# A change to a kernel

A Trainium2 kernel in raw Bass. Each change is traced through the code before it is run; then its result is given, and at the end why.

## The inputs

From the reference program:

~~~python
kernel_name = 'mk_conv_seq_d1_conv_nhwc768_1b4fcf'
_drawn_inputs = setup_inputs
def setup_inputs(seed: int = 0):
    np.random.seed(seed)
    _w = jnp.asarray
    def _rec_inputs():
        import jax
        import jax.numpy as jnp
        _gk = jax.random.key(seed)
        x = -4.65e-05 + 0.9999 * jax.random.normal(jax.random.fold_in(_gk, 1), (4, 128, 128, 768), jnp.float32)
        return x
    x = _rec_inputs()
    def _L0_conv_setup():
        import jax, jax.numpy as jnp
        import numpy as np
        HIDDEN = 768
        NUM_BLOCKS = 8
        BLOCK = HIDDEN // NUM_BLOCKS
        FACTOR = 1
        LAMBDA = 0.01
        SCALE = 0.02
        def _softshrink(v, lam):
            return jnp.sign(v) * jnp.maximum(jnp.abs(v) - lam, 0.0)
        key = jax.random.key(seed)
        k0, k1, k2, k3, k4 = jax.random.split(key, 5)
        B, H, W, C = (4, 128, 128, HIDDEN)
        x = jax.random.normal(k0, (B, H, W, C), dtype=jnp.float32)
        w1 = SCALE * jax.random.normal(k1, (2, NUM_BLOCKS, BLOCK, BLOCK * FACTOR), dtype=jnp.float32)
        b1 = SCALE * jax.random.normal(k2, (2, NUM_BLOCKS, BLOCK * FACTOR), dtype=jnp.float32)
        w2 = SCALE * jax.random.normal(k3, (2, NUM_BLOCKS, BLOCK * FACTOR, BLOCK), dtype=jnp.float32)
        b2 = SCALE * jax.random.normal(k4, (2, NUM_BLOCKS, BLOCK), dtype=jnp.float32)
        return {'x': x, 'w1': w1, 'b1': b1, 'w2': w2, 'b2': b2}
    _L0_conv_all = _L0_conv_setup()
    _L0_conv_in = {k: v for k, v in _L0_conv_all.items() if k in ('w1', 'b1', 'w2', 'b2', )}
    del _L0_conv_all
    return {
        "x": x,
        "L0_conv_w1": _L0_conv_in["w1"],
        "L0_conv_b1": _L0_conv_in["b1"],
        "L0_conv_w2": _L0_conv_in["w2"],
        "L0_conv_b2": _L0_conv_in["b2"],
    }
def setup_inputs(seed=0):
    import zlib
    import numpy as np
    out = dict(_drawn_inputs(seed))
    spreads = {}
    factors = {'L0_conv_b1': 8.0}
    for name, (base, spread) in spreads.items():
        noise = np.random.default_rng([zlib.crc32(name.encode()), seed]).standard_normal(out[name].shape)
        drawn = base * np.exp(spread * noise) if base else spread * noise
        out[name] = jnp.asarray(drawn.astype(out[name].dtype))
    for name, factor in factors.items():
        out[name] = (out[name] * factor).astype(out[name].dtype)
    return out
~~~

## The kernel

This version passes the check below. Parts that the changes do not touch are left out, as marked.

~~~python
from contextlib import ExitStack
import numpy as np
import concourse.bass as bass
from concourse import mybir
F32 = mybir.dt.float32
F32R = mybir.dt.float32r
ALU = mybir.AluOpType
ACT = mybir.ActivationFunctionType
IMAGES, SIZE, HIDDEN, BLOCKS = 4, 128, 768, 8
BLOCK = HIDDEN // BLOCKS
UNITS = IMAGES * BLOCKS
HALF = SIZE // 2
LAMBDA = 0.01
FW_EVEN, FW_ODD, FH, IH, IH_FIRST, FLIP_RE, FLIP_IM, IW_COS, IW_SIN = (slice(SIZE * i, SIZE * (i + 1)) for i in range(9))
GROUPS = [(1, 2, 3, 4), (0, None, HALF, None)] + [tuple(range(k, k + 4)) for k in range(5, HALF - 3, 4)]
GROUPS += [(HALF - 3, HALF - 2, HALF - 1, None)]
NS = len(GROUPS)
REAL = 1
PITCH = SIZE + 4
TILE_ROWS = 3 * SIZE // 4
MIDDLE = TILE_ROWS // 2
THIRD = BLOCK // 3
SPREAD = SIZE // 4
A_ROWS = 4
NA = TILE_ROWS // A_ROWS
CHUNK = 4
NQ = BLOCK // CHUNK
RING = 4
BATCH = 2
F_SLOTS = [(0, HALF + 1), (HALF + 1, SIZE)]
PIECES = [(1, 11), (12, 23), (24, 35), (36, 47)]
NP = len(PIECES)
FOLD_ROWS = 6
NFOLD = 2 * NP
A_ORDER = [g for t in range(NP) for b in range(3) for g in ((t, b), (2 * NP - 1 - t, b))]
def group_rows(t, b):
    if t < NP:
        return [12 * t + 3 * i + b for i in range(A_ROWS)]
    return [j if j < TILE_ROWS else MIDDLE for j in (12 * t + 3 * i + 3 - b for i in range(A_ROWS))]
# ... lines 40 to 45 left out
def image_row(j):
    return 4 * (j // 3) + (0, 1, 3)[j % 3]
# ... lines 48 to 55 left out
def sum_rows(b):
    own = [image_row(j) for j in range(TILE_ROWS)]
    spread = [4 * i + 2 for i in range(SPREAD)]
    last = spread[SPREAD // 2:]
    if b == 0:
        last = last[-1:] + last[:-1]
    return spread[:SPREAD // 2] + own + last
EARLY = 18
INNER = (48, 81)
SEGMENTS = [(0, 0, BLOCK, 0, 0), (0, BLOCK, SIZE, 1, 0), (1, 0, HALF, 1, SIZE - BLOCK), (1, HALF, SIZE, 0, 0),
            (2, 0, BLOCK - HALF, 0, HALF), (2, BLOCK - HALF, SIZE, 1, 0)]
W2_COLUMNS = [tile * 2 * BLOCK for tile, *_ in SEGMENTS]
NEGATED = [(BLOCK, SIZE, 0), (0, HALF, 2 * BLOCK), (BLOCK - HALF, HALF, 4 * BLOCK), (HALF, SIZE, 4 * BLOCK)]
# ... lines 69 to 91 left out
    parts = [even * scale, odd * scale, fh[slot_rows()], ih[:, sum_rows(1)], ih[:, sum_rows(0)], (np.eye(SIZE) + flip) / 2, (np.eye(SIZE) - flip) / 2,
             iw_cos * scale, iw_sin * scale]
    return np.concatenate(parts, axis=1).astype(np.float32)
def fourier_mlp(nc, x, w1, b1, w2, b2, dft, out):
    with ExitStack() as ctx:
        def sb(name, shape, dtype=F32):
            return ctx.enter_context(nc.sbuf_tensor(name, shape, dtype))
        def sem(name):
            return ctx.enter_context(nc.semaphore(name))
        xs = [sb(f"x{i}", [SIZE, TILE_ROWS, SIZE]) for i in range(2)]
        spectrum = sb("spectrum", [SIZE, SIZE * PITCH])
        U = spectrum[:, :].rearrange("p (s j) -> p s j", j=PITCH)
        whole = [sb(f"whole{i}", [SIZE, 2, SIZE, 2]) for i in range(2)]
# ... lines 105 to 110 left out
        sums_high, sums_low = (sb(f"sums_{x}", [SIZE, RING, SIZE, CHUNK], F32R) for x in ("high", "low"))
# ... lines 112 to 120 left out
        LOW_ROW = 32
# ... lines 122 to 126 left out
        psum = ctx.enter_context(nc.psum_tensor("psum", [SIZE, 8, 512], F32))
        def bank(i, p=SIZE, n=512):
            return psum[0:p, i, 0:n]
        E_BANKS, F_BANKS = 3, [0, 1, 7]
        AHEAD = 2
        def bank_a(at):
            return bank(2 + at if at < AHEAD else 4 + at % 4)
        def banks_b(s):
            return 6 if s == 1 else 0
        def bank_b(s, k):
            return bank(banks_b(s) + k // 2)[:, (k % 2) * 2 * BLOCK:(k % 2 + 1) * 2 * BLOCK]
        def both_b(s):
            return psum[:, banks_b(s):banks_b(s) + 2, 0:4 * BLOCK].rearrange("p y (i o) -> p i y o", i=2)
# ... lines 140 to 144 left out
        def rows_d(s):
            return 8 if None not in GROUPS[s] else 6
        def parts_d(s):
            return bank_d(s).rearrange("p q c -> p c q")[:, :, 0:rows_d(s)]
        bank_flip = bank(0, SIZE, 2 * BLOCK).rearrange("p (k c) -> p k c", k=2)
        def bank_e(q):
            return bank(4 + q % E_BANKS).rearrange("p (c h) -> p h c", h=SIZE)
        def bank_f(q):
            return bank(F_BANKS[q % len(F_BANKS)] if q < NQ - 1 else 0).rearrange("p (h c) -> p h c", c=CHUNK)
        def spread_sums(q):
            first = bank_f(q)[:, 0]
            return bass.AP(first.tensor, first.offset, [first.ap[0], [(SIZE - SPREAD // 2) * CHUNK, 2], [CHUNK, SPREAD // 2], [1, CHUNK]])
        def spread_part(t, q):
            b, c = divmod(q * CHUNK, THIRD)
            second = (MIDDLE, MIDDLE + 2, MIDDLE + 1)[b]
            first = t[:, b, BLOCK + c:BLOCK + c + CHUNK]
            return bass.AP(first.tensor, first.offset, [first.ap[0], [(second - b) * SIZE, 2], [3 * SIZE, SPREAD // 2], [1, CHUNK]])
        x_loaded = [[sem(f"x_loaded{i}_{p}") for p in range(NP)] for i in range(2)]
        half_set, x_halved = sem("half_set"), sem("x_halved")
# ... lines 164 to 166 left out
        W_LOADS = 7 + 3 * len(SEGMENTS) + 3
        W_SIGNS = 2 + len(NEGATED)
# ... lines 169 to 172 left out
        middle_done = sem("middle_done")
        u_zeroed = sem("u_zeroed")
        early_gathered, first_halved = sem("early_gathered"), sem("first_halved")
        whole_gathered, halved_gathered = sem("whole_gathered"), sem("halved_gathered")
        a_done, evens_copied, odds_copied = sem("a_done"), sem("evens_copied"), sem("odds_copied")
        b_done, b_copied = sem("b_done"), sem("b_copied")
        c_done, relu_done = sem("c_done"), sem("relu_done")
        d_done, excess_done, shrunk = sem("d_done"), sem("excess_done"), sem("shrunk")
        b2_split, seeded = sem("b2_split"), sem("seeded")
        flip_done, flip_copied = sem("flip_done"), sem("flip_copied")
        e_done, high_copied, low_copied = sem("e_done"), sem("high_copied"), sem("low_copied")
        f_done, f_added = sem("f_done"), sem("f_added")
        pool_steps, dve_sums = sem("pool_steps"), sem("dve_sums")
        unfold_even, unfolded = sem("unfold_even"), sem("unfolded")
        block = ctx.enter_context(nc.Block())
        PAIRS = UNITS // 2
        UNROLL = 2
        PER_IMAGE = BLOCKS // 2
        def channels(m, par):
            return bass.ds((m % PER_IMAGE) * (2 * BLOCK) + par * BLOCK, BLOCK)
        def pixels(t, m, par):
            return t[m // PER_IMAGE].rearrange("h w c -> w h c")[:, :, channels(m, par)]
        def mirrored(t, lo, hi):
            return t[:, TILE_ROWS - hi:TILE_ROWS - lo + 1, :][:, ::-1, :]
# ... lines 197 to 213 left out
        TRANSFERS = [14] + [12] * (NP - 1)
        def columns(s):
            return [k for k, kw in enumerate(GROUPS[s]) if kw is not None]
        def first_parts(lo, hi):
            j = 2 + 2 * GROUPS[0][0]
            return U[:, lo:hi, j:j + 8].rearrange("p s (y c r) -> p c y s r", y=2, c=2)
        def pairs(s):
            return 1 if GROUPS[s][1] is None else 2
        def evict_views(g):
            (t, b), (own, spread) = g, group_slots(*g)
            j = 2 if t < NP else 4
            third = U[b * THIRD:(b + 1) * THIRD, spread:spread + A_ROWS, j:j + SIZE]
            if g == (2 * NP - 1, 0):
                return U[0:BLOCK, own:own + A_ROWS - 1, j:j + SIZE], U[0:BLOCK, HALF:HALF + 1, 2:SIZE + 2], third
            return U[0:BLOCK, own:own + A_ROWS, j:j + SIZE], third
        @block.sync
        def _(sp):
# ... lines 231 to 233 left out
            def load_w(m, par):
                blk = (m % PER_IMAGE) * 2 + par
                def put(dst, src):
                    sp.dma_start(dst, src).then_inc(w_loaded[par], 16)
                put(w1_whole[par][0:BLOCK], w1[:, blk].rearrange("r i o -> i r o"))
                for t, lo, rows in ((w1_whole, BLOCK, slice(HALF, BLOCK)), (w1_halved, 0, slice(0, HALF)),
# ... lines 240 to 277 left out
            for par in range(2):
                for p in range(NP):
                    sp.wait_ge(x_stored[par][p], PAIRS * (16 * TRANSFERS[p]))
        @block.gpsimd
        def _(pool):
            def fold(m, par):
                t = xs[par]
                steps = (m * 2 + par - 1) * (2 * NFOLD)
                for i in range(NFOLD):
                    lo, hi = max(i * FOLD_ROWS, 1), i * FOLD_ROWS + (FOLD_ROWS - 1)
                    if i % 2 == 0:
                        pool.wait_ge(x_loaded[par][i // 2], (m + 1) * (16 * TRANSFERS[i // 2]))
                    up, down, twice = t[:, lo:hi + 1, :], mirrored(t, lo, hi), doubled[:, 0:hi + 1 - lo]
                    if i > 0:
                        pool.wait_ge(x_folded[par], m * NFOLD + i)
                    else:
                        ends, odd, twice_odd = t[:, 0:MIDDLE + 1:MIDDLE, 0:BLOCK], t[:, MIDDLE, BLOCK:], doubled[:, FOLD_ROWS - 1, BLOCK:]
                        pool.tensor_tensor(ends, ends, ends, ALU.add)
                        pool.tensor_tensor(twice_odd, odd, odd, ALU.add)
                        pool.tensor_tensor(t[:, 0, BLOCK:], t[:, 0, BLOCK:], odd, ALU.add)
                    pool.tensor_tensor(twice, down, down, ALU.add).then_inc(pool_steps, 1)
                    pool.tensor_tensor(up, up, down, ALU.add).then_inc(pool_steps, 1)
                    pool.wait_ge(pool_steps, steps + 2 * (i + 1))
                    if i == 0:
                        pool.tensor_tensor(odd, t[:, 0, BLOCK:], twice_odd, ALU.subtract)
                    pool.tensor_tensor(down, up, twice, ALU.subtract).then_inc(x_folded[par], 1)
            def halve(n, par):
                part = xs[par][:, :, BLOCK:]
                pool.wait_ge(a_done, n * NA + NA)
                pool.tensor_tensor(part, part, half[:, :].unsqueeze(2).broadcast_to([SIZE, TILE_ROWS, THIRD]),
                                   ALU.mult).then_inc(x_halved, 1)
            pool.memset(half[:, :], 0.5).then_inc(half_set, 1)
            pool.wait_ge(half_set, 1)
            halve(0, 0)
            fold(0, 1)
            with pool.Fori(1, PAIRS) as m:
                for par in range(2):
                    pool.wait_ge(x_folded[1 - par], (m + par) * NFOLD)
                    halve(m * 2 + par - 1, 1 - par)
                    fold(m, par)
            halve(UNITS - 1, 1)
        @block.scalar
        def _(act):
            def gather(s):
                w, h, first = whole[s % 2], halved[s % 2], GROUPS[s][0]
                if s == REAL:
                    re, im = (U[:, :, j:j + 2].rearrange("p s k -> p k s") for j in (2, SIZE + 2))
                    act.activation(w[0:BLOCK, :, :, 0], re[0:BLOCK], ACT.Copy)
                    act.activation(w[BLOCK:SIZE, :, :, 0], im[HALF:BLOCK], ACT.Copy).then_inc(whole_gathered, 1)
                    act.activation(h[0:HALF, :, 0], im[0:HALF, 0], ACT.Copy)
                    act.activation(h[HALF:SIZE, :, 0], im[0:HALF, 1], ACT.Copy).then_inc(halved_gathered, 1)
                    return
                j = 2 + 2 * first
                if s == 0:
                    parts = first_parts(*INNER)
                    act.activation(w[0:BLOCK, :, slice(*INNER)], parts[0:BLOCK, 0], ACT.Copy)
                    act.activation(w[BLOCK:SIZE, :, slice(*INNER)], parts[HALF:BLOCK, 1], ACT.Copy).then_inc(whole_gathered, 1)
                    return
                if GROUPS[s][3] is None:
                    act.activation(w[0:BLOCK, 0], U[0:BLOCK, :, j:j + 2], ACT.Copy)
                    act.activation(w[BLOCK:SIZE, 0], U[HALF:BLOCK, :, j + 2:j + 4], ACT.Copy)
                    act.activation(w[0:BLOCK, 1, :, 0], U[0:BLOCK, :, j + 4], ACT.Copy)
                    act.activation(w[BLOCK:SIZE, 1, :, 0], U[HALF:BLOCK, :, j + 5], ACT.Copy).then_inc(whole_gathered, 1)
                    act.activation(h[0:HALF], U[0:HALF, :, j + 2:j + 4], ACT.Copy)
                    act.activation(h[HALF:SIZE, :, 0], U[0:HALF, :, j + 5], ACT.Copy).then_inc(halved_gathered, 1)
                    return
                parts = U[:, :, j:j + 8].rearrange("p s (y c r) -> p c y s r", y=2, c=2)
                act.activation(w[0:BLOCK], parts[0:BLOCK, 0], ACT.Copy)
                act.activation(w[BLOCK:SIZE], parts[HALF:BLOCK, 1], ACT.Copy).then_inc(whole_gathered, 1)
                act.activation(h[0:HALF], parts[0:HALF, 1, 0], ACT.Copy)
                act.activation(h[HALF:SIZE], parts[0:HALF, 1, 1], ACT.Copy).then_inc(halved_gathered, 1)
            def forward(n):
                for at in range(0, NA, 2):
                    act.wait_ge(a_done, n * NA + (at + 1))
                    src = bank_a(at).rearrange("p (s j) -> p s j", s=A_ROWS)
                    rows, third = evict_views(A_ORDER[at])
                    act.activation(rows, src[0:BLOCK], ACT.Copy)
                    act.activation(third, src[BLOCK:], ACT.Copy).then_inc(evens_copied, 1)
            def layers(m, par, n):
                act.wait_ge(u_zeroed, n + 2)
                act.wait_ge(evens_copied, n * (NA // 2) + NA // 2)
                act.wait_ge(odds_copied, n * (NA // 2) + NA // 2)
                gather(0)
                act.wait_ge(w_loaded[par], (m + 1) * W_LOADS * 16)
                for s in range(NS + 2):
                    if s + 1 < NS:
                        if s >= 1:
                            act.wait_ge(b_done, n * NS + s)
                        gather(s + 1)
                    for stage in ("sums", "tiles") if s < NS else ("tiles", "sums"):
                        if stage == "sums" and s >= 2:
                            t = s - 2
                            act.wait_ge(d_done, n * NS + (t + 1))
                            if t >= 1:
                                act.wait_ge(shrunk, n * NS + t)
                            act.activation(excess[:, :, 0:rows_d(t)], parts_d(t), ACT.Relu,
                                           bias=over[:, 0:1]).then_inc(excess_done, 1)
                        if stage == "tiles" and 1 <= s <= NS:
                            t = s - 1
                            act.wait_ge(c_done, n * NS + (t + 1))
                            tiles = hidden[t % 2]
                            act.activation(tiles[:, 0, 0:pairs(t)], bank_c[:, 0, 0:pairs(t)], ACT.Relu,
                                           bias=b1t[par][:, 0:1]).then_inc(relu_done, 1)
                            k = pairs(t) if None not in GROUPS[t] else 1
                            act.activation(tiles[:, 1, 0:k], bank_c[:, 1, 0:k], ACT.Relu,
                                           bias=b1t[par][:, 2:3]).then_inc(relu_done, 1)
                act.wait_ge(flip_done, n + 1)
                act.activation(U[:, 0:BLOCK, SIZE + 2:].rearrange("p c k -> p k c"), bank_flip,
                               ACT.Copy).then_inc(flip_copied, 1)
            def inverse(n):
                for q in range(NQ):
                    act.wait_ge(e_done, n * NQ + (q + 1))
                    act.activation(sums_high[:, q % RING], bank_e(q), ACT.Copy).then_inc(high_copied, 1)
            with act.Fori(0, PAIRS // UNROLL) as loop:
                for unit in range(2 * UNROLL):
                    m, par = loop * UNROLL + unit // 2, unit % 2
                    n = m * 2 + par
                    forward(n)
                    layers(m, par, n)
                    inverse(n)
        @block.vector
        def _(dve):
            dve.memset(over[:, :], -LAMBDA).then_inc(padding_set, 1)
# ... lines 401 to 408 left out
            dve.wait_ge(iw_split, 1)
            dve.tensor_tensor(iw_low[:, :, :], iw, iw_high[:, :, :], ALU.subtract).then_inc(iw_split, 1)
            t = xs[0]
            for i, (lo, hi) in enumerate(PIECES):
                up, down = t[:, lo:hi + 1, :], mirrored(t, lo, hi)
                dve.wait_ge(x_loaded[0][i], 16 * TRANSFERS[i])
                if i == 0:
                    ends, odd = t[:, 0:MIDDLE + 1:MIDDLE, 0:BLOCK], t[:, MIDDLE, BLOCK:]
                    dve.tensor_tensor(ends, ends, ends, ALU.add)
                    dve.tensor_tensor(t[:, 0, BLOCK:], t[:, 0, BLOCK:], odd, ALU.add)
                dve.tensor_tensor(up, up, down, ALU.add).then_inc(dve_sums, 1)
                dve.wait_ge(dve_sums, i + 1)
                if i == 0:
                    dve.scalar_tensor_tensor(odd, odd, -2.0, t[:, 0, BLOCK:], op0=ALU.mult, op1=ALU.add)
                dve.scalar_tensor_tensor(down, down, -2.0, up, op0=ALU.mult, op1=ALU.add).then_inc(x_folded[0], 2)
            dve.memset(U[0:BLOCK, HALF + 1:SIZE, 2:4], 0.0).then_inc(u_zeroed, 1)
            def unfold_step(n, par, k):
                x_unit, (lo, hi) = xs[par], PIECES[k // 2]
                up, down = x_unit[:, lo:hi + 1, :], mirrored(x_unit, lo, hi)
                if k == 0:
                    dve.wait_ge(f_added, n * NQ + NQ)
                even, odd = x_unit[:, 0, BLOCK:], x_unit[:, MIDDLE, BLOCK:]
                if k % 2 == 0:
                    if k == 0:
                        dve.tensor_tensor(even, even, odd, ALU.add)
                    dve.tensor_tensor(up, up, down, ALU.add).then_inc(unfold_even, 1)
                else:
                    dve.wait_ge(unfold_even, n * NP + (k // 2 + 1))
                    if k == 1:
                        dve.scalar_tensor_tensor(odd, odd, -2.0, even, op0=ALU.mult, op1=ALU.add)
                    dve.scalar_tensor_tensor(down, down, -2.0, up, op0=ALU.mult, op1=ALU.add).then_inc(unfolded, 1)
            def prepare_step(m, par, k):
                n = m * 2 + par
                if k == 0:
                    dve.wait_ge(w_loaded[par], (m + 1) * W_LOADS * 16)
                if k < 2:
                    part = (w1_whole[par][BLOCK:SIZE, 0], w1_halved[par][:, 0])[k]
                    dve.tensor_scalar(part, part, -1.0, None, ALU.mult).then_inc(w_negated, 1)
                elif k < W_SIGNS:
                    lo, hi, col = NEGATED[k - 2]
                    part = w2t[par][lo:hi, col:col + BLOCK]
                    dve.tensor_scalar(part, part, -1.0, None, ALU.mult).then_inc(w_negated, 1)
                elif k == W_SIGNS:
                    dve.tensor_copy(b2_parts[0:1, :], b2t[par][0:1, :]).then_inc(b2_split, 1)
                elif k == W_SIGNS + 1:
                    dve.tensor_copy(b2_high[LOW_ROW:, :], b2t[par][LOW_ROW:, :]).then_inc(b2_split, 1)
                else:
                    dve.wait_ge(b2_split, n * 3 + 2)
                    dve.tensor_tensor(b2_parts[LOW_ROW:LOW_ROW + 1, :], b2t[par][LOW_ROW:, :], b2_high[LOW_ROW:, :],
                                      ALU.subtract).then_inc(b2_split, 1)
            PREPARE = W_SIGNS + 3
            def forward(n):
                dve.memset(U[0:BLOCK, 0:HALF + 1, SIZE + 2:SIZE + 4], 0.0).then_inc(u_zeroed, 1)
                for at in range(1, NA, 2):
                    dve.wait_ge(a_done, n * NA + (at + 1))
                    src = bank_a(at).rearrange("p (s j) -> p s j", s=A_ROWS)
                    views = evict_views(A_ORDER[at])
                    if len(views) == 3:
                        dve.tensor_copy(views[0], src[0:BLOCK, 0:A_ROWS - 1])
                        dve.tensor_copy(views[1], src[0:BLOCK, A_ROWS - 1:])
                    else:
                        dve.tensor_copy(views[0], src[0:BLOCK])
                    dve.tensor_copy(views[-1], src[BLOCK:]).then_inc(odds_copied, 1)
                    if at in (EARLY - 1, EARLY + 1):
                        dve.wait_ge(evens_copied, n * (NA // 2) + EARLY // 2)
                        dve.wait_ge(odds_copied, n * (NA // 2) + EARLY // 2)
                        lo, hi = (0, INNER[0]) if at < EARLY else (INNER[1], SIZE)
                        parts = first_parts(lo, hi)
                        dve.tensor_copy(whole[0][0:BLOCK, :, lo:hi], parts[0:BLOCK, 0])
                        dve.tensor_copy(whole[0][BLOCK:SIZE, :, lo:hi], parts[HALF:BLOCK, 1]).then_inc(early_gathered, 1)
                        for y in range(2):
                            dve.tensor_copy(halved[0][y * HALF:(y + 1) * HALF, lo:hi], parts[0:HALF, 1, y])
                dve.wait_ge(evens_copied, n * (NA // 2) + NA // 2)
                dve.wait_ge(odds_copied, n * (NA // 2) + NA // 2)
                parts = first_parts(*INNER)
                dve.tensor_copy(halved[0][0:HALF, slice(*INNER)], parts[0:HALF, 1, 0])
                dve.tensor_copy(halved[0][HALF:SIZE, slice(*INNER)], parts[0:HALF, 1, 1]).then_inc(first_halved, 1)
            def layers(m, par, n, first, last):
                for s in range(NS + 2):
                    if s < NS:
                        k = pairs(s)
                        dve.wait_ge(b_done, n * NS + (s + 1))
                        dve.tensor_copy(mixed[s % 2][:, 0:k], both_b(s)[:, 0:k]).then_inc(b_copied, 1)
                    for stage in ("sums", "tiles") if s < NS else ("tiles", "sums"):
                        if stage == "sums" and s >= 2:
                            t, rows = s - 2, rows_d(s - 2)
                            j = 2 + 2 * GROUPS[t][0]
                            dst = real_kw[:, :, :] if t == REAL else U[:, 0:BLOCK, j:j + rows]
                            dve.wait_ge(excess_done, n * NS + (t + 1))
                            dve.scalar_tensor_tensor(dst, parts_d(t), LAMBDA, excess[:, :, 0:rows], op0=ALU.add,
                                                     op1=ALU.min).then_inc(shrunk, 1)
                        if stage == "tiles" and 1 <= s <= NS:
                            t = s - 1
                            dve.wait_ge(c_done, n * NS + (t + 1))
                            dve.tensor_scalar(middle[t % 2][:, 0:pairs(t)], middle_c[:, 0:pairs(t)], b1t[par][:, 1:2], 0.0,
                                              ALU.add, ALU.max).then_inc(middle_done, 1)
                    if 2 <= s < NS:
                        k = rows_d(s) // 2
                        dve.wait_ge(shrunk, n * NS + (s - 1))
                        dve.tensor_copy(bank_d(s).rearrange("p (k r) c -> p k r c", r=2)[:, 0:k],
                                        b2_rows[par][:, :, :].unsqueeze(1).broadcast_to([SIZE, k, 2, BLOCK])).then_inc(seeded, 1)
                    if s < 2 * NP and not first:
                        unfold_step(n - 1, 1 - par, s)
                    if 2 * NP <= s < 2 * NP + PREPARE and not last:
                        prepare_step(m + par, 1 - par, s - 2 * NP)
            def inverse(par, n):
                x_unit = xs[par]
                for batch in range(0, NQ + BATCH, BATCH):
                    for q in range(batch, batch + BATCH):
                        if q < NQ:
                            dve.wait_ge(high_copied, n * NQ + (q + 1))
                            dve.tensor_tensor(sums_low[:, q % RING], bank_e(q), sums_high[:, q % RING],
                                              ALU.subtract).then_inc(low_copied, 1)
                    for q in range(batch - BATCH, batch):
                        if q >= 0:
                            dve.wait_ge(f_done, n * NQ + (q + 1))
                            part = x_unit[:, :, q * CHUNK:(q + 1) * CHUNK]
                            dve.scalar_tensor_tensor(part, part, 0.5, bank_f(q)[:, SPREAD // 2:SIZE - SPREAD // 2], op0=ALU.mult, op1=ALU.add)
                            part = spread_part(x_unit, q)
                            if q == 0:
                                dve.wait_ge(x_halved, n + 1)
                            dve.tensor_tensor(part, part, spread_sums(q), ALU.add).then_inc(f_added, 1)
            def turn(loop, first=False, last=False):
                for unit in range(2 * UNROLL):
                    m, par = loop * UNROLL + unit // 2, unit % 2
                    n = m * 2 + par
                    forward(n)
                    layers(m, par, n, first and unit == 0, last and unit == 2 * UNROLL - 1)
                    inverse(par, n)
            for k in range(PREPARE):
                prepare_step(0, 0, k)
            turn(0, first=True)
            with dve.Fori(1, PAIRS // UNROLL - 1) as loop:
                turn(loop)
            turn(PAIRS // UNROLL - 1, last=True)
            for k in range(2 * NP):
                unfold_step(UNITS - 1, 1, k)
        @block.tensor
        def _(pe):
            def mat(columns):
                return mats[:, columns]
            def stage_a(m, par, n, first, end):
                for at, g in list(enumerate(A_ORDER))[first:end]:
                    if at % (NA // NP) == 0:
                        pe.wait_ge(x_folded[par], m * NFOLD + 2 * (at // (NA // NP) + 1))
                    if at >= AHEAD + 4:
                        pe.wait_ge(odds_copied if at % 2 else evens_copied, n * (NA // 2) + (at // 2 - 1))
                    if at == 3:
                        pe.wait_ge(f_added, n * NQ)
                    for i, j in enumerate(group_rows(*g)):
                        last = pe.matmul(bank_a(at)[:, i * SIZE:(i + 1) * SIZE], xs[par][:, j, :],
                                         mat(FW_EVEN if g[0] < NP else FW_ODD), start=True, stop=True)
                        if j == MIDDLE:
                            last = pe.matmul(bank_a(at)[0:BLOCK, i * SIZE:(i + 1) * SIZE], xs[par][:, j, 0:BLOCK],
                                             mat(FW_EVEN), start=True, stop=True)
                    last.then_inc(a_done, 1)
            def stage_b_whole(par, n, s):
                if s == 0:
                    pe.wait_ge(w_negated, (n + 1) * W_SIGNS)
                    pe.wait_ge(f_added, n * NQ)
                    pe.wait_ge(early_gathered, n * 2 + 2)
                elif s >= 2:
                    pe.wait_ge(b_copied, n * NS + (s if s > 2 else 1))
                pe.wait_ge(whole_gathered, n * NS + (s + 1))
                for k in columns(s):
                    pe.matmul(bank_b(s, k), whole[s % 2][:, k // 2, :, k % 2], w1_whole[par][:, :, :].rearrange("p r o -> p (r o)"),
                              start=k % 2 == 0, stop=False, skip_group_check=True)
            def stage_b_halved(par, n, s):
# ... lines 577 to 580 left out
                for i in range(2):
                    for y in range(2):
                        if i + 2 * y in columns(s):
                            rows = slice(y * HALF, (y + 1) * HALF)
                            last = pe.matmul(bank_b(s, i + 2 * y), halved[s % 2][rows, :, i],
                                             w1_halved[par][rows, :, :].rearrange("p r o -> p (r o)"),
                                             start=False, stop=True, skip_group_check=True)
                last.then_inc(b_done, 1)
            def stage_c(n, s):
                pe.wait_ge(b_copied, n * NS + (s + 1))
                if s >= 1:
                    pe.wait_ge(relu_done, n * (2 * NS) + 2 * s)
                    pe.wait_ge(middle_done, n * NS + s)
                for i in range(pairs(s)):
                    flat = mixed[s % 2][:, i].rearrange("p y o -> p (y o)")
                    out = [bank_c[:, 0, i], middle_c[:, i], bank_c[:, 1, i]]
                    for tile in range(3 if i + 2 in columns(s) else 2):
                        last = pe.matmul(out[tile], flat[:, tile * SIZE:(tile + 1) * SIZE], mat(FH), start=True, stop=True)
                last.then_inc(c_done, 1)
            def sums_d(s, k):
                return bank_d(s)[:, 2 * k:2 * k + 2]
# ... lines 602 to 619 left out
            def stage_d_middle(par, n, s):
                pe.wait_ge(middle_done, n * NS + (s + 1))
                for i in range(2):
                    for y in range(2):
                        if i + 2 * y in columns(s):
                            rows = slice(y * HALF, (y + 1) * HALF)
                            last = pe.matmul(sums_d(s, i + 2 * y), middle[s % 2][rows, i], w2_tile(par, rows, 1),
                                             start=False, stop=True, skip_group_check=True)
                last.then_inc(d_done, 1)
            def flip(n):
                pe.wait_ge(b_copied, n * NS + NS)
                pe.wait_ge(shrunk, n * NS + (REAL + 1))
                pe.matmul(bank_flip, mat(FLIP_RE), real_kw[:, :, 0::4].rearrange("p c k -> p k c"), start=True, stop=False)
                pe.matmul(bank_flip, mat(FLIP_IM), real_kw[:, :, 1::4].rearrange("p c k -> p k c"), start=False, stop=True).then_inc(flip_done, 1)
            def stage_e(n, q):
                if q == 0:
                    pe.wait_ge(shrunk, n * NS + NS)
                    pe.wait_ge(flip_copied, n + 1)
                if q >= E_BANKS:
                    pe.wait_ge(low_copied, n * NQ + (q - E_BANKS + 1))
                for i in range(CHUNK):
                    last = pe.matmul(bank_e(q)[:, :, i], U[:, q * CHUNK + i, 4:], mat(IH_FIRST if q * CHUNK < THIRD else IH), start=True, stop=True)
                last.then_inc(e_done, 1)
            def stage_f(n, q):
                pe.wait_ge(low_copied, n * NQ + (q + 1))
                if q == NQ - 1:
                    pe.wait_ge(f_added, n * NQ + (NQ - 2))
                elif q >= len(F_BANKS):
                    pe.wait_ge(f_added, n * NQ + (q - len(F_BANKS) + 1))
                for j, (lo, hi) in enumerate(F_SLOTS):
                    high, low, out = sums_high[:, q % RING, lo:hi], sums_low[:, q % RING, lo:hi], bank_f(q)[:, lo:hi]
                    pe.matmul(out, iw_high[:, j], high, start=True, stop=False)
                    pe.matmul(out, iw_high[:, j], low, start=False, stop=False)
                    last = pe.matmul(out, iw_low[:, j], high, start=False, stop=True)
                last.then_inc(f_done, 1)
            def layers(par, n):
                for s in range(NS + 2):
                    if s < NS:
                        stage_b_whole(par, n, s)
                    if s == NS:
                        flip(n)
                        stage_c(n, NS - 1)
                    if s >= 2:
                        stage_d_outer(par, n, s - 2)
                        stage_d_middle(par, n, s - 2)
                    if s < NS:
                        stage_b_halved(par, n, s)
                    if 1 <= s < NS:
                        stage_c(n, s - 1)
            def inverse(n):
                for batch in range(0, NQ + BATCH, BATCH):
                    for q in range(batch, batch + BATCH):
                        if q < NQ:
                            stage_e(n, q)
                    for q in range(batch - BATCH, batch):
                        if q >= 0:
                            stage_f(n, q)
            pe.wait_ge(iw_split, 2)
            pe.wait_ge(mats_loaded, 16)
            pe.wait_ge(padding_set, 5)
            with pe.Fori(0, PAIRS // UNROLL) as loop:
                for unit in range(2 * UNROLL):
                    m, par = loop * UNROLL + unit // 2, unit % 2
                    n = m * 2 + par
                    stage_a(m, par, n, AHEAD if unit else 0, NA)
                    layers(par, n)
                    if unit + 1 < 2 * UNROLL:
                        stage_a(m + par, 1 - par, n + 1, 0, AHEAD)
                    inverse(n)
INPUTS = ["x", "L0_conv_w1", "L0_conv_b1", "L0_conv_w2", "L0_conv_b2"]
def kernel(**inputs):
    import concourse.bacc as bacc
    from concourse.bass_utils import run_bass_kernel_spmd
    nc = bacc.Bacc("TRN2", target_bir_lowering=False, num_devices=1, dynamic_dma_scratch_size=1024)
    arrays = {name: np.ascontiguousarray(inputs[name]) for name in INPUTS}
    arrays["dft"] = constants()
    args = [nc.dram_tensor(name, a.shape, F32, kind="ExternalInput").ap() for name, a in arrays.items()]
    out = nc.dram_tensor("out", arrays["x"].shape, F32, kind="ExternalOutput").ap()
    fourier_mlp(nc, *args, out)
    result = run_bass_kernel_spmd(nc, [arrays], core_ids=[0])
    return result.results[0]["out"]
~~~

## The check

Each version is built for the chip and then run in the instruction-level simulator with its race detector on. The run must end, and the outputs must be finite and agree with the reference within bounds. A version can fail by a data race, a semaphore race, a deadlock, NaN or inf, wrong values, a read of memory that it has not written, or a refusal by the build. The simulator fills memory that was never written with NaN and refuses most reads of bytes that still belong to an earlier tile. The race detector takes semaphore waits and drains, with what follows from them, as order. Queue order serves between TensorE's matmuls and transposes, except in the row-tile case below; on another engine it does not order a compute instruction's write after an earlier compute instruction's read, whatever the distance. It also counts as data races, when nothing orders them, two engines on one PSUM bank and 32-partition quadrant, reads included; two matmuls from different row tiles of one tiling mode into one bank and quadrant; and two Pool instructions in which different Q7 cores both read or both write the same 16 partitions, the cores being counted from each operand's start partition. A wait on an engine's compute instruction covers its earlier compute instructions. Most reads of SBUF or PSUM bytes last written under another tensor's name are refused, padding included.

## Change 1, to the kernel above

~~~diff
--- before.py
+++ after.py
@@ -27,6 +27,8 @@
 NQ = BLOCK // CHUNK
 RING = 4
 BATCH = 2
+LATE = 2
+NF = NQ - LATE
 F_SLOTS = [(0, HALF + 1), (HALF + 1, SIZE)]
 PIECES = [(1, 11), (12, 23), (24, 35), (36, 47)]
 NP = len(PIECES)
@@ -60,6 +62,8 @@
     if b == 0:
         last = last[-1:] + last[:-1]
     return spread[:SPREAD // 2] + own + last
+A_ACT = [at for at in range(NA) if at % 2 == 0 or at == NA - 3]
+A_DVE = [at for at in range(NA) if at not in A_ACT]
 EARLY = 18
 INNER = (48, 81)
 SEGMENTS = [(0, 0, BLOCK, 0, 0), (0, BLOCK, SIZE, 1, 0), (1, 0, HALF, 1, SIZE - BLOCK), (1, HALF, SIZE, 0, 0),
@@ -130,7 +134,7 @@
         E_BANKS, F_BANKS = 3, [0, 1, 7]
         AHEAD = 2
         def bank_a(at):
-            return bank(2 + at if at < AHEAD else 4 + at % 4)
+            return bank(2 + at if at < AHEAD else 4 + (at + 1) % 4)
         def banks_b(s):
             return 6 if s == 1 else 0
         def bank_b(s, k):
@@ -150,7 +154,7 @@
         def bank_e(q):
             return bank(4 + q % E_BANKS).rearrange("p (c h) -> p h c", h=SIZE)
         def bank_f(q):
-            return bank(F_BANKS[q % len(F_BANKS)] if q < NQ - 1 else 0).rearrange("p (h c) -> p h c", c=CHUNK)
+            return bank(F_BANKS[q % len(F_BANKS)] if q < NF else 2 + q - NF).rearrange("p (h c) -> p h c", c=CHUNK)
         def spread_sums(q):
             first = bank_f(q)[:, 0]
             return bass.AP(first.tensor, first.offset, [first.ap[0], [(SIZE - SPREAD // 2) * CHUNK, 2], [CHUNK, SPREAD // 2], [1, CHUNK]])
@@ -174,14 +178,14 @@
         u_zeroed = sem("u_zeroed")
         early_gathered, first_halved = sem("early_gathered"), sem("first_halved")
         whole_gathered, halved_gathered = sem("whole_gathered"), sem("halved_gathered")
-        a_done, evens_copied, odds_copied = sem("a_done"), sem("evens_copied"), sem("odds_copied")
+        a_done, act_copied, dve_copied = sem("a_done"), sem("act_copied"), sem("dve_copied")
         b_done, b_copied = sem("b_done"), sem("b_copied")
         c_done, relu_done = sem("c_done"), sem("relu_done")
         d_done, excess_done, shrunk = sem("d_done"), sem("excess_done"), sem("shrunk")
         b2_split, seeded = sem("b2_split"), sem("seeded")
         flip_done, flip_copied = sem("flip_done"), sem("flip_copied")
         e_done, high_copied, low_copied = sem("e_done"), sem("high_copied"), sem("low_copied")
-        f_done, f_added = sem("f_done"), sem("f_added")
+        f_done, f_added, f_late_added = sem("f_done"), sem("f_added"), sem("f_late_added")
         pool_steps, dve_sums = sem("pool_steps"), sem("dve_sums")
         unfold_even, unfolded = sem("unfold_even"), sem("unfolded")
         block = ctx.enter_context(nc.Block())
@@ -329,9 +333,7 @@
                     return
                 j = 2 + 2 * first
                 if s == 0:
-                    parts = first_parts(*INNER)
-                    act.activation(w[0:BLOCK, :, slice(*INNER)], parts[0:BLOCK, 0], ACT.Copy)
-                    act.activation(w[BLOCK:SIZE, :, slice(*INNER)], parts[HALF:BLOCK, 1], ACT.Copy).then_inc(whole_gathered, 1)
+                    act.activation(w[0:BLOCK, :, slice(*INNER)], first_parts(*INNER)[0:BLOCK, 0], ACT.Copy).then_inc(whole_gathered, 1)
                     return
                 if GROUPS[s][3] is None:
                     act.activation(w[0:BLOCK, 0], U[0:BLOCK, :, j:j + 2], ACT.Copy)
@@ -347,16 +349,16 @@
                 act.activation(h[0:HALF], parts[0:HALF, 1, 0], ACT.Copy)
                 act.activation(h[HALF:SIZE], parts[0:HALF, 1, 1], ACT.Copy).then_inc(halved_gathered, 1)
             def forward(n):
-                for at in range(0, NA, 2):
+                for at in A_ACT:
                     act.wait_ge(a_done, n * NA + (at + 1))
                     src = bank_a(at).rearrange("p (s j) -> p s j", s=A_ROWS)
                     rows, third = evict_views(A_ORDER[at])
                     act.activation(rows, src[0:BLOCK], ACT.Copy)
-                    act.activation(third, src[BLOCK:], ACT.Copy).then_inc(evens_copied, 1)
+                    act.activation(third, src[BLOCK:], ACT.Copy).then_inc(act_copied, 1)
             def layers(m, par, n):
                 act.wait_ge(u_zeroed, n + 2)
-                act.wait_ge(evens_copied, n * (NA // 2) + NA // 2)
-                act.wait_ge(odds_copied, n * (NA // 2) + NA // 2)
+                act.wait_ge(act_copied, (n + 1) * len(A_ACT))
+                act.wait_ge(dve_copied, (n + 1) * len(A_DVE))
                 gather(0)
                 act.wait_ge(w_loaded[par], (m + 1) * W_LOADS * 16)
                 for s in range(NS + 2):
@@ -388,13 +390,20 @@
                 for q in range(NQ):
                     act.wait_ge(e_done, n * NQ + (q + 1))
                     act.activation(sums_high[:, q % RING], bank_e(q), ACT.Copy).then_inc(high_copied, 1)
-            with act.Fori(0, PAIRS // UNROLL) as loop:
+            def body(loop, unit, last=False):
+                m, par = loop * UNROLL + (unit + 1) // 2, (unit + 1) % 2
+                n = m * 2 + par
+                inverse(n - 1)
+                forward(n)
+                layers(m, par, n)
+            forward(0)
+            layers(0, 0, 0)
+            with act.Fori(0, PAIRS // UNROLL - 1) as loop:
                 for unit in range(2 * UNROLL):
-                    m, par = loop * UNROLL + unit // 2, unit % 2
-                    n = m * 2 + par
-                    forward(n)
-                    layers(m, par, n)
-                    inverse(n)
+                    body(loop, unit)
+            for unit in range(2 * UNROLL - 1):
+                body(PAIRS // UNROLL - 1, unit, last=unit == 2 * UNROLL - 2)
+            inverse(UNITS - 1)
         @block.vector
         def _(dve):
             dve.memset(over[:, :], -LAMBDA).then_inc(padding_set, 1)
@@ -426,7 +435,8 @@
                 x_unit, (lo, hi) = xs[par], PIECES[k // 2]
                 up, down = x_unit[:, lo:hi + 1, :], mirrored(x_unit, lo, hi)
                 if k == 0:
-                    dve.wait_ge(f_added, n * NQ + NQ)
+                    dve.wait_ge(f_added, n * NF + NF)
+                    dve.wait_ge(f_late_added, n * LATE + LATE)
                 even, odd = x_unit[:, 0, BLOCK:], x_unit[:, MIDDLE, BLOCK:]
                 if k % 2 == 0:
                     if k == 0:
@@ -459,7 +469,7 @@
             PREPARE = W_SIGNS + 3
             def forward(n):
                 dve.memset(U[0:BLOCK, 0:HALF + 1, SIZE + 2:SIZE + 4], 0.0).then_inc(u_zeroed, 1)
-                for at in range(1, NA, 2):
+                for at in A_DVE:
                     dve.wait_ge(a_done, n * NA + (at + 1))
                     src = bank_a(at).rearrange("p (s j) -> p s j", s=A_ROWS)
                     views = evict_views(A_ORDER[at])
@@ -468,19 +478,20 @@
                         dve.tensor_copy(views[1], src[0:BLOCK, A_ROWS - 1:])
                     else:
                         dve.tensor_copy(views[0], src[0:BLOCK])
-                    dve.tensor_copy(views[-1], src[BLOCK:]).then_inc(odds_copied, 1)
+                    dve.tensor_copy(views[-1], src[BLOCK:]).then_inc(dve_copied, 1)
                     if at in (EARLY - 1, EARLY + 1):
-                        dve.wait_ge(evens_copied, n * (NA // 2) + EARLY // 2)
-                        dve.wait_ge(odds_copied, n * (NA // 2) + EARLY // 2)
+                        dve.wait_ge(act_copied, n * len(A_ACT) + EARLY // 2)
+                        dve.wait_ge(dve_copied, n * len(A_DVE) + EARLY // 2)
                         lo, hi = (0, INNER[0]) if at < EARLY else (INNER[1], SIZE)
                         parts = first_parts(lo, hi)
                         dve.tensor_copy(whole[0][0:BLOCK, :, lo:hi], parts[0:BLOCK, 0])
                         dve.tensor_copy(whole[0][BLOCK:SIZE, :, lo:hi], parts[HALF:BLOCK, 1]).then_inc(early_gathered, 1)
                         for y in range(2):
                             dve.tensor_copy(halved[0][y * HALF:(y + 1) * HALF, lo:hi], parts[0:HALF, 1, y])
-                dve.wait_ge(evens_copied, n * (NA // 2) + NA // 2)
-                dve.wait_ge(odds_copied, n * (NA // 2) + NA // 2)
+                dve.wait_ge(act_copied, (n + 1) * len(A_ACT))
+                dve.wait_ge(dve_copied, (n + 1) * len(A_DVE))
                 parts = first_parts(*INNER)
+                dve.tensor_copy(whole[0][BLOCK:SIZE, :, slice(*INNER)], parts[HALF:BLOCK, 1]).then_inc(early_gathered, 1)
                 dve.tensor_copy(halved[0][0:HALF, slice(*INNER)], parts[0:HALF, 1, 0])
                 dve.tensor_copy(halved[0][HALF:SIZE, slice(*INNER)], parts[0:HALF, 1, 1]).then_inc(first_halved, 1)
             def layers(m, par, n, first, last):
@@ -511,50 +522,65 @@
                         unfold_step(n - 1, 1 - par, s)
                     if 2 * NP <= s < 2 * NP + PREPARE and not last:
                         prepare_step(m + par, 1 - par, s - 2 * NP)
+            def add(par, n, q):
+                x_unit = xs[par]
+                dve.wait_ge(f_done, n * NQ + (q + 1))
+                part = x_unit[:, :, q * CHUNK:(q + 1) * CHUNK]
+                dve.scalar_tensor_tensor(part, part, 0.5, bank_f(q)[:, SPREAD // 2:SIZE - SPREAD // 2], op0=ALU.mult, op1=ALU.add)
+                part = spread_part(x_unit, q)
+                if q == 0:
+                    dve.wait_ge(x_halved, n + 1)
+                dve.tensor_tensor(part, part, spread_sums(q), ALU.add).then_inc(f_added if q < NF else f_late_added, 1)
             def inverse(par, n):
-                x_unit = xs[par]
-                for batch in range(0, NQ + BATCH, BATCH):
+                for batch in range(0, NQ, BATCH):
                     for q in range(batch, batch + BATCH):
-                        if q < NQ:
-                            dve.wait_ge(high_copied, n * NQ + (q + 1))
-                            dve.tensor_tensor(sums_low[:, q % RING], bank_e(q), sums_high[:, q % RING],
-                                              ALU.subtract).then_inc(low_copied, 1)
+                        dve.wait_ge(high_copied, n * NQ + (q + 1))
+                        dve.tensor_tensor(sums_low[:, q % RING], bank_e(q), sums_high[:, q % RING],
+                                          ALU.subtract).then_inc(low_copied, 1)
                     for q in range(batch - BATCH, batch):
                         if q >= 0:
-                            dve.wait_ge(f_done, n * NQ + (q + 1))
-                            part = x_unit[:, :, q * CHUNK:(q + 1) * CHUNK]
-                            dve.scalar_tensor_tensor(part, part, 0.5, bank_f(q)[:, SPREAD // 2:SIZE - SPREAD // 2], op0=ALU.mult, op1=ALU.add)
-                            part = spread_part(x_unit, q)
-                            if q == 0:
-                                dve.wait_ge(x_halved, n + 1)
-                            dve.tensor_tensor(part, part, spread_sums(q), ALU.add).then_inc(f_added, 1)
-            def turn(loop, first=False, last=False):
-                for unit in range(2 * UNROLL):
-                    m, par = loop * UNROLL + unit // 2, unit % 2
-                    n = m * 2 + par
-                    forward(n)
-                    layers(m, par, n, first and unit == 0, last and unit == 2 * UNROLL - 1)
-                    inverse(par, n)
+                            add(par, n, q)
+            def forward_next(n, m, par):
+                forward(n)
+                for q in range(NF, NQ):
+                    add(1 - par, n - 1, q)
+            def body(loop, unit, last=False):
+                m, par = loop * UNROLL + (unit + 1) // 2, (unit + 1) % 2
+                n = m * 2 + par
+                inverse(1 - par, n - 1)
+                forward_next(n, m, par)
+                layers(m, par, n, False, last)
             for k in range(PREPARE):
                 prepare_step(0, 0, k)
-            turn(0, first=True)
-            with dve.Fori(1, PAIRS // UNROLL - 1) as loop:
-                turn(loop)
-            turn(PAIRS // UNROLL - 1, last=True)
+            forward(0)
+            layers(0, 0, 0, True, False)
+            with dve.Fori(0, PAIRS // UNROLL - 1) as loop:
+                for unit in range(2 * UNROLL):
+                    body(loop, unit)
+            for unit in range(2 * UNROLL - 1):
+                body(PAIRS // UNROLL - 1, unit, last=unit == 2 * UNROLL - 2)
+            inverse(1, UNITS - 1)
+            for q in range(NF, NQ):
+                add(1, UNITS - 1, q)
             for k in range(2 * NP):
                 unfold_step(UNITS - 1, 1, k)
         @block.tensor
         def _(pe):
             def mat(columns):
                 return mats[:, columns]
-            def stage_a(m, par, n, first, end):
+            def stage_a(m, par, n, first, end, end_of=None):
                 for at, g in list(enumerate(A_ORDER))[first:end]:
                     if at % (NA // NP) == 0:
                         pe.wait_ge(x_folded[par], m * NFOLD + 2 * (at // (NA // NP) + 1))
                     if at >= AHEAD + 4:
-                        pe.wait_ge(odds_copied if at % 2 else evens_copied, n * (NA // 2) + (at // 2 - 1))
-                    if at == 3:
-                        pe.wait_ge(f_added, n * NQ)
+                        if at % 2 == 0:
+                            pe.wait_ge(act_copied, n * len(A_ACT) + (at // 2 - 1))
+                        else:
+                            pe.wait_ge(dve_copied, n * len(A_DVE) + (at // 2 - 1))
+                    elif end_of is not None and at == AHEAD:
+                        pe.wait_ge(f_added, end_of * NF + (NF - 1))
+                    elif end_of is not None and at > AHEAD + 1:
+                        pe.wait_ge(low_copied, end_of * NQ + (NQ - 5 + at - AHEAD + 1))
                     for i, j in enumerate(group_rows(*g)):
                         last = pe.matmul(bank_a(at)[:, i * SIZE:(i + 1) * SIZE], xs[par][:, j, :],
                                          mat(FW_EVEN if g[0] < NP else FW_ODD), start=True, stop=True)
@@ -565,8 +591,8 @@
             def stage_b_whole(par, n, s):
                 if s == 0:
                     pe.wait_ge(w_negated, (n + 1) * W_SIGNS)
-                    pe.wait_ge(f_added, n * NQ)
-                    pe.wait_ge(early_gathered, n * 2 + 2)
+                    pe.wait_ge(f_added, n * NF)
+                    pe.wait_ge(early_gathered, (n + 1) * 3)
                 elif s >= 2:
                     pe.wait_ge(b_copied, n * NS + (s if s > 2 else 1))
                 pe.wait_ge(whole_gathered, n * NS + (s + 1))
@@ -588,6 +614,8 @@
                 last.then_inc(b_done, 1)
             def stage_c(n, s):
                 pe.wait_ge(b_copied, n * NS + (s + 1))
+                if s == 0:
+                    pe.wait_ge(f_late_added, n * LATE)
                 if s >= 1:
                     pe.wait_ge(relu_done, n * (2 * NS) + 2 * s)
                     pe.wait_ge(middle_done, n * NS + s)
@@ -642,10 +670,8 @@
                 last.then_inc(e_done, 1)
             def stage_f(n, q):
                 pe.wait_ge(low_copied, n * NQ + (q + 1))
-                if q == NQ - 1:
-                    pe.wait_ge(f_added, n * NQ + (NQ - 2))
-                elif q >= len(F_BANKS):
-                    pe.wait_ge(f_added, n * NQ + (q - len(F_BANKS) + 1))
+                if len(F_BANKS) <= q < NF:
+                    pe.wait_ge(f_added, n * NF + (q - len(F_BANKS) + 1))
                 for j, (lo, hi) in enumerate(F_SLOTS):
                     high, low, out = sums_high[:, q % RING, lo:hi], sums_low[:, q % RING, lo:hi], bank_f(q)[:, lo:hi]
                     pe.matmul(out, iw_high[:, j], high, start=True, stop=False)
@@ -667,25 +693,35 @@
                     if 1 <= s < NS:
                         stage_c(n, s - 1)
             def inverse(n):
-                for batch in range(0, NQ + BATCH, BATCH):
+                for batch in range(0, NQ, BATCH):
                     for q in range(batch, batch + BATCH):
-                        if q < NQ:
-                            stage_e(n, q)
+                        stage_e(n, q)
                     for q in range(batch - BATCH, batch):
                         if q >= 0:
                             stage_f(n, q)
+            def late(n):
+                for q in range(NF, NQ):
+                    stage_f(n, q)
+            def body(loop, unit):
+                m, par = loop * UNROLL + unit // 2, unit % 2
+                n = m * 2 + par
+                layers(par, n)
+                stage_a(m + par, 1 - par, n + 1, 0, AHEAD)
+                inverse(n)
+                stage_a(m + par, 1 - par, n + 1, AHEAD, NA, end_of=n)
+                late(n)
             pe.wait_ge(iw_split, 2)
             pe.wait_ge(mats_loaded, 16)
             pe.wait_ge(padding_set, 5)
-            with pe.Fori(0, PAIRS // UNROLL) as loop:
+            stage_a(0, 0, 0, 0, NA)
+            with pe.Fori(0, PAIRS // UNROLL - 1) as loop:
                 for unit in range(2 * UNROLL):
-                    m, par = loop * UNROLL + unit // 2, unit % 2
-                    n = m * 2 + par
-                    stage_a(m, par, n, AHEAD if unit else 0, NA)
-                    layers(par, n)
-                    if unit + 1 < 2 * UNROLL:
-                        stage_a(m + par, 1 - par, n + 1, 0, AHEAD)
-                    inverse(n)
+                    body(loop, unit)
+            for unit in range(2 * UNROLL - 1):
+                body(PAIRS // UNROLL - 1, unit)
+            layers(1, UNITS - 1)
+            inverse(UNITS - 1)
+            late(UNITS - 1)
 INPUTS = ["x", "L0_conv_w1", "L0_conv_b1", "L0_conv_w2", "L0_conv_b2"]
 def kernel(**inputs):
     import concourse.bacc as bacc
~~~

### Trace

1. Hunks in order.
- Constants: LATE=2, NF=22 (NQ=24).
- `A_ACT`: the 12 even `at` plus 21, so 13. `A_DVE`: 1,3..19,23, so 11.
- `bank_a`: for at>=2, bank 4+(at+1)%4.
- `bank_f`: q<22 in 0,1,7; q=22 in bank 2, q=23 in bank 3.
- Semaphores: `act_copied`, `dve_copied` and `f_late_added` come in.
- ACT: `gather(0)` loses its 32-partition copy to DVE; `forward` walks `A_ACT`; the loop is rotated to inverse(n-1), forward(n), layers(n).
- DVE: `forward` walks `A_DVE` and adds a copy with a third `early_gathered`; `add` is split out, and adds 22 and 23 follow forward(n+1); loop rotated.
- PE: `stage_a` has new waits and `end_of`; `stage_b_whole`, `stage_c` and `stage_f` waits change; `late`; loop rotated.

2. Loop coverage. PAIRS=16, UNROLL=2, so `Fori(0, 7)` gives 28 bodies and the tail 3. PE: stage_a(0), bodies n=0..30, then layers, inverse and late of 31. ACT and DVE: layers(0), bodies n=1..31 (unit 3 gives m=2·loop+2, par=0, n=4·loop+4), then inverse(31). DVE's `last` falls on n=31, so no prepare runs past the end. Every unit is met once per engine.

3. Eviction split. The three-view group (7,0) is `A_ORDER[1]`, still on DVE. `A_ORDER[21]` is (4,1), with two views, so ACT's `rows, third = evict_views(...)` unpacks. ACT may read PSUM and write SBUF, in the same form as its even groups.

4. Bank reuse inside stage_a (at against at-4). at=6, bank 7: act_copied >= 13n+2 means 0 and 2 are copied. at=7, bank 4: dve_copied >= 11n+2 means 1 and 3. at=20, bank 5: 9 ACT copies reach 16. at=21, bank 6: 9 DVE copies reach 17. at=22, bank 7: 10 ACT copies reach 18, since 21 sorts after 20. at=23, bank 4: 10 DVE copies reach 19. All exact.

5. Can at=2..5 of unit n+1 overwrite banks still read by inverse(n)? Bank 7 last holds F q=20; `end_of * NF + (NF - 1)` requires 21 adds, 0..20, which matches. Bank 4 last holds E q=21. at=3 has no wait of its own, but PE's earlier stage_f(21) waited low_copied >= 24n+22. Bank 5 holds E q=22 and needs low_copied 23, yet at=4 waits for 24-5+4-2+1 = 22. Bank 6 holds E q=23 and needs 24, and at=5 waits for only 23.

6. That looks one short, so DVE's order matters. In batch 22 DVE issues low(22), low(23), then add(20), add(21). The at=2 wait for 21 adds is on add(20), later on the same engine than both low copies. A wait on an engine's compute instruction covers its earlier compute instructions, so both DVE reads are finished before at=2. ACT's reads of those banks precede them through `dve.wait_ge(high_copied, n * NQ + (q + 1))`. The weak numbers are redundant and the banks are free.

7. F q=21 is in bank 0, which stage_a never touches. The next writer is stage_b s=0, behind `f_added, n * NF`, all 22 adds of every earlier unit. In `stage_f`, q=3 waits for one add and bank 0's previous user is q=0; q=21 waits for 19, its predecessor being q=18.

8. Late banks 2 and 3 hold at=0 and at=1 of unit n+1 when late(n) comes. PE has by then waited for act_copied >= 13(n+1)+10 and dve_copied >= 11(n+1)+10, covering at=0 and at=1. For unit 31 no stage_a intervenes; earlier layer readers lie behind stage_e's `shrunk` (DVE) and `flip_copied` (ACT) waits. The Trainium skill makes same bank and quadrant access by two engines an error, so the reverse direction matters too: DVE reads banks 2 and 3 in adds 22 and 23 of n. In layers(n+1), stage_c s=0 waits f_late_added >= 2(n+1), before any stage_a(n+2) write there. stage_b s=0 and s=1 use 0,1 and 6,7. The definitions of `bank_c`, `middle_c` and `bank_d` are left out; the new wait sits at the first stage_c, and stage_d comes after it on PE.

9. SBUF `U`: does forward(n+1) overwrite what stage_e(n) reads? ACT passed e_done for all 24 in its inverse; DVE passed high_copied for all 24 before its memset and copies. Stage_e(n) has therefore finished.

10. Ring of four in sums_high/sums_low: slots 2 and 3 hold q=22 and 23 until late(n). Unit n+1 rewrites them after e_done for its q=2 and q=3, which PE issues after late(n). Inside a unit, e(4) follows f(0). Order holds, and DVE's low writes follow high_copied.

11. Early gathering. At at=17 and 19, both in `A_DVE`, 9 ACT copies reach at=16 and 9 DVE copies reach 17, the former threshold. The moved copy `whole[0][BLOCK:SIZE, :, slice(*INNER)]` follows full waits of 13(n+1) and 11(n+1). It writes partitions 96..127 while ACT writes 0..95, so they are disjoint. Stage_b s=0 waits early_gathered 3(n+1) and whole_gathered 17n+1 (NS=17). ACT's gather(2), the next writer, waits b_done, which follows that stage_b. The former ACT write and its increment remain one per s. stage_b_halved's start is left out, and its names survive.

12. Does the rotation deadlock? PE's stage_a(n+1) at=2 needs DVE's add(20), which needs f(20), already issued. at>=6 needs ACT forward(n+1), after ACT inverse(n), whose 24 e_done come before. DVE forward(n+1) needs a_done only; adds 22 and 23 need late(n), which follows stage_a, itself needing only DVE evictions. Stage_a(n+1) also needs Pool's fold(n+1), fed by unit n-1's unfold inside DVE layers(n), before inverse(n). Pool's halve(n) needs stage_a(n), which precedes layers(n), so add(0)'s x_halved wait is met. stage_c's f_late wait needs adds DVE does before layers(n+1). No cycle appears. store_piece and load_w are left out.

13. Unfold of n waits f_added 22n+22 and f_late_added 2n+2, so both add streams are covered. Late adds write xs[par] while stage_a(n+1) reads xs[1-par]. Each new semaphore has one incrementing engine.

14. Forecast: a pass. The riskiest access is stage_a at=4 and 5 writing banks 5 and 6 under low_copied counts that are one short. It is closed by at=2's `pe.wait_ge(f_added, end_of * NF + (NF - 1))`, since add(20) follows low(23) on DVE. The residue is the unseen layouts of bank_c and bank_d.

Verdict before the run: it passes the check (chance of passing: 85 in 100).

### Result

The version passed the check.

## Why change 1 passed

A near version failed with a data race:

~~~text
PsumBankConflict: PSUM bank conflict (core 0): Activation READ(psum) and the earlier PE WRITE(psum) both use PSUM bank 6, partitions 0-31, and nothing orders them: the earlier instruction is PE instruction #702 and engine Activation is only synchronized with PE instructions through #686.
Prior Instruction I-9006 :  PE Matmult out=[dt.float32@psum_set+3456:[[4096, 128], [1, 128]]] in=[dt.float32@mats_set:[[896, 128], [1, 128]], dt.float32@x1_set+1280:[[12288, 128], [1, 128]]] start_tensor_calc=True stop_tensor_calc=True tile_size=(128, 128) tile_position=(0, 0)  update:S[a_done]++1
[cut]
~~~

From that version to this one:

~~~diff
--- before.py
+++ after.py
@@ -135,5 +135,5 @@
         AHEAD = 2
         def bank_a(at):
-            return bank(2 + at if at < AHEAD else 4 + at % 4)
+            return bank(2 + at if at < AHEAD else 4 + (at + 1) % 4)
         def banks_b(s):
             return 6 if s == 1 else 0
@@ -578,6 +578,8 @@
                         else:
                             pe.wait_ge(dve_copied, n * len(A_DVE) + (at // 2 - 1))
-                    if at == 3 and end_of is not None:
+                    elif end_of is not None and at == AHEAD:
                         pe.wait_ge(f_added, end_of * NF + (NF - 1))
+                    elif end_of is not None and at > AHEAD + 1:
+                        pe.wait_ge(low_copied, end_of * NQ + (NQ - 5 + at - AHEAD + 1))
                     for i, j in enumerate(group_rows(*g)):
                         last = pe.matmul(bank_a(at)[:, i * SIZE:(i + 1) * SIZE], xs[par][:, j, :],
~~~

The place most likely to break is the start of `stage_a` for unit n+1. It now runs before `late(n)`, while the last inverse banks may still be read. Bank 4 held E q=21, bank 5 q=22, bank 6 q=23, and bank 7 F q=20.

In the kernel before the change `stage_f(23)` came first: its `low_copied` wait for 24 covered banks 4 to 6, and its `f_added` wait for 22 adds covered bank 7. Moving F 22 and 23 into `late` removed that cover.

Here at=2 takes bank 7 and waits `pe.wait_ge(f_added, end_of * NF + (NF - 1))`. That is 21 adds, ending with add(20). DVE issues low(22) and low(23) before add(20), and each follows `high_copied`. By the check's stated rule, a wait on an engine's compute instruction covers its earlier compute instructions. So every read of banks 4 to 6 is ordered too.

The near version put at=2 in bank 6 and waited only at at=3. The message's output offset 3456 is bank 6, column 384, and its input is `x1` row 10: the fourth matmul of group (0, 1), at=2. Stage_f 20 and 21 (12 matmuls) plus four make 16, and 702-686 is 16. The Activation read is therefore likely `bank_e(23)`.

On the chip (not run), the Trainium skill makes two engines in one bank and quadrant an error.

The trace in hindsight. The forecast was right. One step is false in part: step 12 says that DVE's forward(n+1) needs `a_done` only and that `stage_a` needs only DVE evictions. DVE's `forward` also waits for `act_copied`, and `stage_a` waits for `act_copied` at even at>=6, as the same step says earlier, and for `x_folded`. The conclusion stands, because ACT's `forward` waits only for `a_done`, and each `act_copied` wait in `stage_a` and in DVE's `forward` asks only for copies of groups whose `a_done` comes earlier, so no cycle closes. Step 6 decided it. Step 5's counts recompute: at=4 waits for 22 where E q=22 needs 23, and at=5 waits for 23 where q=23 needs 24. Step 6 closes both through add(20), the 21st add, issued after low(23). The near version confirms that a bank reused before that wait, bank 6 at at=2, does race. The pass settles, for the simulator, the doubts that rested on left-out lines: the `bank_c` and `bank_d` layouts in step 8, the start of `stage_b_halved` in step 11, and `store_piece` and `load_w` in step 12.

To carry over. When work that waited on the last readers of PSUM banks is moved later, check the first write to each reused bank in the new order, and find which earlier wait on the same queue covers every engine still reading it.
